# A change to a kernel

A Trainium2 kernel in raw Bass. Each change is traced through the code before it is run; then its result is given, and at the end why.

## The inputs

From the reference program:

~~~python
kernel_name = 'mk_seq_postln_d2_jaxref_r8_3ea232'
~~~

The reference program's inputs, by name, type and shape:

~~~text
L0_attn_x: float32 [4, 512, 256]
L0_attn_wq: float32 [256, 256]
L0_attn_wk: float32 [256, 64]
L0_attn_wv: float32 [256, 64]
L0_attn_wo: float32 [256, 256]
L0_attn_sink: float32 [1, 16, 1, 1]
L0_ffn_w_gate: int8 [256, 1024]
L0_ffn_w_up: int8 [256, 1024]
L0_ffn_w_down: int8 [1024, 256]
L0_ffn_s_gate: float32 [1024]
L0_ffn_s_up: float32 [1024]
L0_ffn_s_down: float32 [256]
L1_attn_w_qkv: float32 [768, 256]
L1_attn_b_qkv: float32 [768]
L1_attn_w_out: float32 [256, 256]
L1_attn_b_out: float32 [256]
L1_ffn_gate_w: float32 [16, 256]
L1_ffn_w1: bfloat16 [16, 176, 256]
L1_ffn_w2: bfloat16 [16, 256, 176]
L1_ffn_w3: bfloat16 [16, 176, 256]
L1_ffn_sw1: bfloat16 [352, 256]
L1_ffn_sw2: bfloat16 [256, 352]
L1_ffn_sw3: bfloat16 [352, 256]
~~~

## The kernel

This version passes the check below. Parts that the changes do not touch are left out, as marked.

~~~python
import numpy as np
import concourse.bass as bass
from concourse import mybir
from contextlib import ExitStack
F32, F32R, BF16 = mybir.dt.float32, mybir.dt.float32r, mybir.dt.bfloat16
I8, I32, U32 = mybir.dt.int8, mybir.dt.int32, mybir.dt.uint32
ALU = mybir.AluOpType
ACT = mybir.ActivationFunctionType
AX = mybir.AxisListType
P = 128
B, T, C = 4, 512, 256
NT, KC = T // P, C // P
H, HD = 16, 16
KVH0 = 4
HALF_WINDOW = 64
NG, GH = 4, 4
NQKV = (C + 2 * KVH0 * HD, 3 * C)
QKH = (H + KVH0, 2 * H)
INTER = 1024
NI = INTER // P
E, I = 16, 176
SHARED = 2
# ... lines 23 to 28 stand in the diff
SCALE = HD ** -0.5
MASKED = -1e30
STACK = 64
SHIFT = 3 * HD
PAIRS = H // 2
# ... lines 34 to 47 left out
    return [(q0, middle, q0 + HALF_WINDOW - kt * P, 1), (middle, q0 + n, 0, -1)]
PARTS = ([[(0, 0), (1, 192)], [(2, 0), (3, 256)]],
# ... lines 50 to 56 stand in the diff
MAX_HEADS = tuple([min(GH, 512 // query_tile_keys(l, t)[1]) for t in range(NT)] for l in (0, 1))
MAX_ITEMS = tuple([(t, j) for t in range(NT) for j in range(GH // MAX_HEADS[l][t])] for l in (0, 1))
# ... lines 59 to 61 left out
    def __init__(self, sem, per, primed=0, before=0):
        self.sem, self.per, self.primed, self.before = sem, per, primed, before
# ... lines 64 to 79 left out
def rotary_tables():
    half = HD // 2
    inv = (np.float32(1.0) / np.float32(10000.0) ** (np.arange(half, dtype=np.float32) / np.float32(half))).astype(np.float32)
    f = np.arange(T, dtype=np.float32)[:, None] * inv[None, :]
    c, s = np.cos(f).astype(np.float32), np.sin(f).astype(np.float32)
# ... lines 85 to 91 stand in the diff
    def sb(name, shape, dt=F32):
        return scope[-1].enter_context(nc.sbuf_tensor(name, shape, dt))
    def signal(name, per, primed=0):
        return Signal(ctx.enter_context(nc.semaphore(name)), per, primed)
# ... lines 96 to 103 stand in the diff
        ident_r = sb("ident_r", [P, P], F32R)
        ident_b = sb("ident_b", [P, P], BF16)
        band = sb("band", [P, 256], BF16)
        causal_q = sb("causal_q", [P, P], BF16)
        rot = sb("rot", [P, NT, 2, HD])
        carry = sb("carry", [P, 8])
        carry_p = sb("carry_p", [P, 2 * NG * 3])
        idle_b = sb("idle_b", [P, 512], BF16)
# ... lines 112 to 127 stand in the diff
        y_tmp = sb("y_tmp", [P, 2, C])
        gw_raw = sb("gw_raw", [P, KC, E])
# ... lines 130 to 141 left out
        su_sb = sb("su_sb", [P, NI])
        sd_sb = sb("sd_sb", [P, C])
# ... lines 144 to 150 stand in the diff
        wqkv_s, wo_s = [wqkv0_s, wqkv1_s], [wo0_s, wo1_s]
        attn_scope = ExitStack()
        scope.append(attn_scope)
        prob = sb("prob", [P, PROB_BUFS, GH, 512])
# ... lines 155 to 159 left out
        shift_row = sb("shift_row", [GH, 2, T], F32R)
# ... lines 161 to 181 left out
        w13_sb = sb("w13_sb", [P, NE, KC, 2 * I], F32R)
# ... lines 183 to 185 left out
        idxf = sb("idxf", [P, TT, 2])
        tsum = sb("tsum", [P, TT])
        topw_all = sb("topw_all", [P, TT, 2])
        slot_f = sb("slot_f", [P, TT, 2])
        slot = sb("slot", [P, TT, 2], U32)
        w2_sb = sb("w2_sb", [IH, NE, 2, C], F32R)
        y_all = sb("y_all", [P, TT, C])
# ... lines 193 to 200 left out
        pos_hot = sb("pos_hot", [P, TT, 2, E])
        past = sb("past", [P, NS, E])
# ... lines 203 to 215 stand in the diff
        scope.pop()
        phase2.close()
        def tile_of(buffer, width, l, t):
# ... lines 219 to 225 stand in the diff
            return tile_of(rot_s, QKH[l] * HD, l, t)
        HEAD_STEPS = NT + 2
        N1 = len(PARTS[1])
        HEAD_SLOT = NG + 2 - HEAD_STEPS // N1
        assert HEAD_STEPS % N1 == 0 and HEAD_SLOT >= NG
        w_in = [signal(f"w_in{i}", 0) for i in range(4)]
        consts_in = signal("consts_in", 0)
# ... lines 233 to 237 left out
        x0_in = signal("x0_in", 16)
# ... lines 239 to 247 left out
        sh_tr, sh_out = (staged(n, NG, NG) for n in ("sh_tr", "sh_out"))
        sh_row = [staged(f"sh_row{g}", 2 * 16, 2 * 16) for g in range(NG)]
        scored, exped = (staged(n, *[NG * GH * len(PARTS[l]) for l in (0, 1)]) for n in ("scored", "exped"))
# ... lines 251 to 262 left out
        zero_x = signal("zero_x", 0)
# ... lines 264 to 268 left out
        slotted, owned = signal("slotted", 0), signal("owned", 0)
        scattered = signal("scattered", 0)
        U = SHARED * TT
        xg_tr, xg_hi, xg_lo, sh_up, sh_silu, sh_h, sh_htr, sh_hhi, sh_hlo, sh_down, sh_y = (signal(n, 0) for n in (
            "xg_tr", "xg_hi", "xg_lo", "sh_up", "sh_silu", "sh_h", "sh_htr", "sh_hhi", "sh_hlo", "sh_down", "sh_y"))
        xs_in = [signal(f"xs_in{r}", 0) for r in range(4)]
# ... lines 275 to 283 stand in the diff
            raw = (wqkv0, wo0, wqkv1, wo1)
# ... lines 285 to 291 stand in the diff
                        sp.wait_ge(*sh_out[l].at(b, g + 1))
                        for parity in (0, 1):
                            sp.dma_start(qT[STACK * parity + SHIFT:STACK * parity + SHIFT + 1, 2 * g:2 * g + 2, :].bitcast(F32),
# ... lines 295 to 307 stand in the diff
                load(q, q)
            for m in range((NS - 4) // 4):
                for r in range(4):
# ... lines 311 to 316 stand in the diff
            sp.wait_ge(y_out.sem, 16 * B)
        @block.gpsimd
        def _(pool):
            n_made = [0]
            def then(ins):
# ... lines 322 to 327 stand in the diff
            pool.dma_start(wg_sb[:], w_gate.bitcast(I8).rearrange("(k p) n -> p k n", p=P)).then_inc(w_int8.sem, 16)
            pool.dma_start(wu_sb[:], w_up.bitcast(I8).rearrange("(k p) n -> p k n", p=P)).then_inc(w_int8.sem, 16)
            pool.dma_start(wd_sb[:], w_down.bitcast(I8).rearrange("(k p) n -> p k n", p=P)).then_inc(w_int8.sem, 16)
            then(pool.tensor_copy(ident_r[:], ident[:]))
            then(pool.memset(ident_b[:], 0.0))
            then(pool.affine_select(out=ident_b[:], in_=ident_b[:], compare_op=ALU.not_equal, fill=1.0, base=0,
                                    pattern=[[-1, P]], channel_multiplier=1))
            then(pool.memset(band[:], 0.0))
            then(pool.affine_select(out=band[:], in_=band[:], compare_op=ALU.is_ge, fill=MASKED, base=0,
                                    pattern=[[1, 256]], channel_multiplier=-1))
            then(pool.affine_select(out=band[:], in_=band[:], compare_op=ALU.is_ge, fill=MASKED, base=2 * HALF_WINDOW,
                                    pattern=[[-1, 256]], channel_multiplier=1))
            then(pool.memset(causal_q[:], 0.0))
            then(pool.affine_select(out=causal_q[:], in_=causal_q[:], compare_op=ALU.is_ge, fill=MASKED, base=0,
                                    pattern=[[-1, P]], channel_multiplier=1))
# ... lines 343 to 346 left out
            then(pool.memset(ones_b[:], 1.0))
            then(pool.memset(tri[:], 0.0))
            then(pool.affine_select(out=tri[:], in_=tri[:], compare_op=ALU.is_ge, fill=1.0, base=0,
                                    pattern=[[-1, P]], channel_multiplier=1))
            then(pool.iota(iota_s[:], pattern=[[P, NS]], base=0, channel_multiplier=0,
# ... lines 352 to 362 stand in the diff
            assert n_made[0] == MADE
            def project_rest(b, l, t):
                nh, kvh = QKH[l], (KVH0, H)[l]
# ... lines 366 to 369 left out
                pool.tensor_tensor(out=rot_c[:, 0:nh * HD].rearrange("p (h d) -> p h d", d=HD),
                                   in0=qkv_tile(l, t)[:, 0:nh * HD].rearrange("p (h d) -> p h d", d=HD),
                                   in1=cos, op=ALU.mult).then_inc(cosd[l].sem, 1)
# ... lines 373 to 378 left out
            def batch(b, last):
# ... lines 380 to 384 left out
                for l in (0, 1):
                    if l == 1:
                        for t in range(NT):
                            project_rest(b, 1, t)
                        if last:
                            pool.dma_start(w13_sb[:, E:NE, :, :], w13[:, E:NE, :, :]).then_inc(shared_in.sem, 16)
# ... lines 391 to 397 left out
                    for g in range(NG):
                        for p, part in enumerate(PARTS[l]):
                            buf = (g * len(PARTS[l]) + p) % PROB_BUFS
                            pool.wait_ge(*exped[l].at(b, (g * len(PARTS[l]) + p + 1) * GH))
                            c = (l * NG + g) * 3 + p
                            pool.tensor_tensor(out=carry_p[:, c:c + 1], in0=neg_half[:], in1=neg_half[:], op=ALU.add)
                            for kt, col in part:
                                q0, n = key_tile_queries(l, kt)
                                for lo_q, hi_q, base, sign in unseen(l, kt):
                                    sel = prob[:, buf, :, col + lo_q - q0:col + hi_q - q0]
                                    ins = pool.affine_select(out=sel, in_=sel, compare_op=ALU.is_ge, fill=0.0, base=base,
                                                             pattern=[[0, GH], [sign, hi_q - lo_q]], channel_multiplier=-sign)
# ... lines 410 to 412 left out
                    if l == 1 and last:
                        pool.wait_ge(*scored[1].at(b, NG * GH * len(PARTS[1])))
# ... lines 415 to 418 left out
                    if l == 0:
                        for m in range(NI):
                            pool.wait_ge(*f_hi.at(b, m + 1))
                            pool.tensor_tensor(out=fT[:, 1, m, :], in0=fuse_sb[:, m % 2, :],
                                               in1=fT[:, 0, m, :].bitcast(F32), op=ALU.subtract).then_inc(f_lo.sem, 1)
                        rstd_of(1)
            for k in range(HEAD_STEPS):
                head_step(0, k)
# ... lines 427 to 468 stand in the diff
            act.dma_start(bqkv_sb[:], b_qkv.partition_broadcast(P)).then_inc(consts_in.sem, 16)
            act.dma_start(bout_sb[:], b_out.partition_broadcast(P)).then_inc(consts_in.sem, 16)
            act.dma_start(gw_raw[:], gate_w.rearrange("(k p) e -> p k e", p=P)).then_inc(gw_in.sem, 16)
            dst = (wqkv_s[0], wo_s[0], wqkv_s[1], wo_s[1])
            def load_table(i, func):
                act.activation(table_out[:, i:i + 1], table_in[:], func)
            def weights_hi(i):
                act.wait_ge(w_in[i].sem, 16)
                act.activation(dst[i][:, 0, :, :], w_raw[i][:], ACT.Copy).then_inc(w_hi.sem, 1)
            act.wait_ge(start_dve.sem, 1)
# ... lines 479 to 485 stand in the diff
                act.activation(xT[:, 0, :, t * P:(t + 1) * P],
                               ps[:, bank0 + t % 2, 0:C].rearrange("p (k q) -> p k q", k=KC),
                               ACT.Copy).then_inc(hi[n].sem, 1)
            def logits_out(turn):
                act.wait_ge(*logits.at(turn, 1))
                act.activation(logit_all[:, turn * NT:(turn + 1) * NT, :], ps[:, 0, 0:NT * E].rearrange("p (t e) -> p t e", e=E), ACT.Copy).then_inc(logit_kept.sem, 1)
            def head_step(b, k):
                if k < NT:
                    split_hi(b, "x0", k, bank0=0)
                if 1 <= k <= NT:
                    act.wait_ge(*qkv[0].at(b, k))
                    act.activation(qkv_tile(0, k - 1), ps[:, 2, 0:NQKV[0]], ACT.Copy).then_inc(qkv_out[0].sem, 1)
            def stack(b, l, t):
                act.wait_ge(*roped[l].at(b, t + 1))
# ... lines 500 to 506 stand in the diff
                nk = QKH[l] - H
                k = rot_tile(l, t)[:, C:C + nk * HD].rearrange("p (h d) -> p h d", d=HD)
                if l == 1:
                    kd = k_st[:, :, 0:4 * HD].rearrange("p h (r d) -> p h r d", r=2)[:, :, :, 0:HD]
                    act.activation(kd, k.unsqueeze(2).to_broadcast([P, H, 2, HD]), ACT.Copy).then_inc(st_hi[l].sem, 1)
                else:
# ... lines 513 to 515 left out
                    act.activation(kk[:, :, :, 2 * HD:3 * HD], kb, ACT.Copy).then_inc(st_hi[l].sem, 1)
                if t >= 1:
                    stack_out(b, l, t - 1)
            def stack_out(b, l, t):
                act.wait_ge(*q_tr[l].at(b, t + 1))
                act.activation(qT[:, :, t * P:(t + 1) * P], ps[:, 2:4, :].rearrange("p a (n q) -> p (a n) q", q=P),
                               ACT.Copy).then_inc(q_out[l].sem, 1)
                n_blk = (KVH0, PAIRS)[l]
                act.wait_ge(*k_tr[l].at(b, t + 1))
                act.activation(kT[STACK:P, 1:2 * n_blk:2, t * P:(t + 1) * P],
                               ps[STACK:P, K_BANK[l]:K_BANK[l] + 2, :].rearrange("p a (n q) -> p (a n) q", q=P)[:, 0:n_blk, :],
                               ACT.Copy).then_inc(k_odd[l].sem, 1)
            def batch(b, last):
                def attention(l):
# ... lines 530 to 535 left out
                        stack_out(b, 1, NT - 1)
                    def shift_out(g):
# ... lines 538 to 548 stand in the diff
                            act.wait_ge(*o_tr[l].at(b, g))
                        act.activation(oT[:], ps[:, 6, :], ACT.Copy).then_inc(oT_out[l].sem, 1)
                    for s in range(NG + 2):
# ... lines 552 to 561 left out
                        for p in range(n_parts):
                            n = PART_COLS[l][p]
                            part = g * n_parts + p
                            if part >= PROB_BUFS:
                                act.wait_ge(*pv[l].at(b, part - PROB_BUFS + 1))
# ... lines 567 to 579 stand in the diff
                                    oT_copy(g - 1)
                            if l == 1 and s >= HEAD_SLOT and not last:
                                head_step(b + 1, (s - HEAD_SLOT) * N1 + p)
                    if l == 0:
                        load_table(0, ACT.Silu)
# ... lines 585 to 590 left out
                for m in range(NI):
# ... lines 592 to 594 left out
                    act.activation(gate_sb[:, m % 2, :], ps[:, m % 2, :], ACT.Silu,
                                   scale=sg_sb[:, m:m + 1]).then_inc(silued.sem, 1)
                    if m >= 1:
                        act.wait_ge(*fused.at(b, m))
                        act.activation(fT[:, 0, m - 1, :], fuse_sb[:, (m - 1) % 2, :], ACT.Copy).then_inc(f_hi.sem, 1)
                act.wait_ge(*fused.at(b, NI))
                act.activation(fT[:, 0, NI - 1, :], fuse_sb[:, (NI - 1) % 2, :], ACT.Copy).then_inc(f_hi.sem, 1)
# ... lines 602 to 617 left out
            act.activation(gw_s[:, 0, :, :], gw_raw[:], ACT.Copy).then_inc(gw_split.sem, 1)
# ... lines 619 to 624 left out
            act.wait_ge(*logit_kept.at(B - 1, 1))
            act.activation(score[:], logit_all[:], ACT.Exp, scale=-1.0).then_inc(exp_l.sem, 1)
            load_table(2, ACT.Silu)
            def shared_in_hi(t):
                act.wait_ge(xg_tr.sem, t + 1)
                act.activation(xgT[:, 0, :, t % 4 * P:(t % 4 + 1) * P],
                               ps[:, (2, 7)[t % 2], 0:C].rearrange("p (k q) -> p k q", k=KC), ACT.Copy).then_inc(xg_hi.sem, 1)
            shared_in_hi(0)
            shared_in_hi(1)
            for u in range(U + 1):
                if u % 2 == 0 and u // 2 + 2 < TT:
                    shared_in_hi(u // 2 + 2)
                if u < U:
                    act.wait_ge(sh_up.sem, u + 1)
                    act.activation(act_a[:, u % 2, :], ps[:, u % 2, 0:I], ACT.Silu).then_inc(sh_silu.sem, 1)
                if u >= 1:
                    act.wait_ge(sh_htr.sem, u)
# ... lines 642 to 647 stand in the diff
                    act.activation(xsT[:, r % 2, 0, :, :], ps[:, 3 + r % 2, 0:C].rearrange("p (k n) -> p k n", k=KC),
                                   ACT.Copy).then_inc(xs_hi.sem, 1)
# ... lines 650 to 652 left out
                if on(2):
                    act.wait_ge(e_htr.sem, q - 1)
# ... lines 655 to 665 stand in the diff
                dve.wait_ge(w_hi.sem, i + 1)
# ... lines 667 to 673 stand in the diff
                                  in0=ps[:, bank0 + t % 2, 0:C].rearrange("p (k q) -> p k q", k=KC),
                                  in1=xT[:, 0, :, t * P:(t + 1) * P].bitcast(F32),
                                  op=ALU.subtract).then_inc(lo[n].sem, 1)
            def rope(b, l, t):
# ... lines 678 to 691 left out
                dve.tensor_tensor(out=rot_tile(l, t), in0=rot_tile(l, t), in1=rot_c[:, 0:nh * HD],
                                  op=ALU.add).then_inc(roped[l].sem, 1)
            def stack(b, l, t):
                nk = QKH[l] - H
# ... lines 696 to 702 stand in the diff
                if l == 1:
                    dve.tensor_tensor(out=k_st[:, :, HD:2 * HD], in0=k, in1=k_st[:, :, 0:HD].bitcast(F32),
                                      op=ALU.subtract).then_inc(st_lo[l].sem, 1)
                else:
                    kk = k_st[:, 0:2 * KVH0, :].rearrange("p (h r) s -> p h r s", r=2)
                    dve.tensor_tensor(out=kk[:, :, :, HD:2 * HD], in0=k.unsqueeze(2).to_broadcast([P, KVH0, 2, HD]),
                                      in1=kk[:, :, :, 0:HD].bitcast(F32), op=ALU.subtract).then_inc(st_lo[l].sem, 1)
# ... lines 710 to 722 left out
            def batch(b, last):
                steps = [0]
                def then(ins, carrier=False):
                    steps[0] += 1
                    ins.then_inc(dve_step.sem, 1)
                    dve.wait_ge(*dve_step.at(b, steps[0]))
                    if carrier:
                        dve.memset(carry[:, 0:1], 0.0)
# ... lines 731 to 760 left out
                def attention(l):
# ... lines 762 to 790 left out
                    for s in range(NG + 2):
                        if s < NG:
                            for i, (t, j) in enumerate(MAX_ITEMS[l]):
# ... lines 794 to 797 left out
                                dve.tensor_reduce(out=negmax[:, t, s * GH + j * mh:s * GH + (j + 1) * mh],
                                                  in_=ps[:, k % 3, 0:mh * n].rearrange("p (h n) -> p h n", n=n),
                                                  axis=AX.X, op=ALU.max, negate=True).then_inc(maxed[l].sem, 1)
# ... lines 801 to 861 left out
            for s in (0, 1):
                ins = dve.tensor_tensor(out=hot_all[:, :, s, :], in0=iota_e[:].unsqueeze(1).to_broadcast([P, TT, E]),
# ... lines 864 to 866 left out
            dve.tensor_tensor(out=chosen[:], in0=hot_all[:, :, 0, :], in1=hot_all[:, :, 1, :], op=ALU.add).then_inc(counted.sem, 1)
# ... lines 868 to 877 left out
            after(dve.tensor_tensor(out=tile_inc[:], in0=tile_inc[:], in1=room[:].unsqueeze(2).to_broadcast([P, E, TT]), op=ALU.add))
            after(dve.tensor_tensor(out=pos[:], in0=ps[:, 5, 0:TT * E].rearrange("p (t e) -> p t e", e=E),
                                    in1=tile_inc[:].rearrange("p e t -> p t e"), op=ALU.add))
            for s in (0, 1):
                ins = dve.tensor_tensor(out=pos_hot[:, :, s, :], in0=pos[:], in1=hot_all[:, :, s, :], op=ALU.mult)
# ... lines 883 to 888 stand in the diff
            after(dve.tensor_reduce(out=owner_f[:], in_=past[:], axis=AX.X, op=ALU.add))
            dve.tensor_scalar(out=owner[:], in0=owner_f[:], scalar1=float(E - 1), scalar2=None, op0=ALU.min).then_inc(owned.sem, 1)
            def shared_in_lo(t):
                dve.wait_ge(xg_hi.sem, t + 1)
                dve.tensor_tensor(out=xgT[:, 1, :, t % 4 * P:(t % 4 + 1) * P],
                                  in0=ps[:, (2, 7)[t % 2], 0:C].rearrange("p (k q) -> p k q", k=KC),
                                  in1=xgT[:, 0, :, t % 4 * P:(t % 4 + 1) * P].bitcast(F32),
                                  op=ALU.subtract).then_inc(xg_lo.sem, 1)
            shared_in_lo(0)
            shared_in_lo(1)
            for u in range(U + 2):
                if u % 2 == 0 and u // 2 + 2 < TT:
                    shared_in_lo(u // 2 + 2)
                if u < U:
                    dve.wait_ge(sh_silu.sem, u + 1)
                    dve.tensor_tensor(out=h_sb[:, u % 2, :], in0=ps[:, u % 2, I:2 * I], in1=act_a[:, u % 2, :],
                                      op=ALU.mult).then_inc(sh_h.sem, 1)
                if 1 <= u <= U:
                    dve.wait_ge(sh_hhi.sem, u)
                    dve.tensor_tensor(out=hT[:, (u - 1) % 2, 1, :, :],
                                      in0=ps[0:IH, 3 + (u - 1) % 2, 0:2 * P].rearrange("p (k q) -> p k q", k=2),
                                      in1=hT[:, (u - 1) % 2, 0, :, :].bitcast(F32), op=ALU.subtract).then_inc(sh_hlo.sem, 1)
# ... lines 911 to 923 stand in the diff
                                      op=ALU.mult).then_inc(e_h.sem, 1)
                if on(2):
                    dve.wait_ge(e_hhi.sem, q - 1)
                    dve.tensor_tensor(out=hT[:, (r - 2) % 2, 1, :, :], in0=ps[0:IH, 5 + (r - 2) % 2, 0:2 * P].rearrange("p (k n) -> p k n", k=2),
                                      in1=hT[:, (r - 2) % 2, 0, :, :].bitcast(F32), op=ALU.subtract).then_inc(e_hlo.sem, 1)
                if on(3):
                    dve.wait_ge(e_down.sem, q - 2)
                    if not (isinstance(q, int) and q - 3 < 4):
                        dve.wait_ge(ys_kept[(r - 3) % 4].sem, before(3) * 16)
                    dve.tensor_copy(ys_sb[:, (r - 3) % 4, :], ps[:, (2, 7)[(r - 3) % 2], 0:C]).then_inc(e_y.sem, 1)
            run_steps(dve, vector_step)
            n_y = [0]
            def y_then(ins):
# ... lines 937 to 960 stand in the diff
            pe.wait_ge(w_lo.sem, 1)
# ... lines 962 to 996 left out
            def stack_tr(b, l, t):
# ... lines 998 to 1001 left out
                elif l == 0:
# ... lines 1003 to 1009 stand in the diff
                if t >= 1:
# ... lines 1011 to 1264 left out
            def tensor_step(q, r, on, before):
# ... lines 1266 to 1290 left out
                if on(3):
                    e = expert_of(q, 3)
                    pe.wait_ge(e_hlo.sem, q - 2)
                    if not (first and q < 5):
                        pe.wait_ge(e_y.sem, q - 4)
                    for part in (0, 1):
                        for k in (0, 1):
                            ins = pe.matmul(ps[:, (2, 7)[(r - 3) % 2], 0:C], hT[:, (r - 3) % 2, part, k, :], w2_sb[:, bass.ds(e, 1), k, :],
                                            start=(part + k == 0), stop=(part + k == 2))
                    ins.then_inc(e_down.sem, 1)
                steps_done.append(q)
            pe.wait_ge(owned.sem, 1)
            pe.wait_ge(w13_in.sem, 16 * E // 4)
# ... lines 1304 to 1318 stand in the diff
        "wo1": g["L1_attn_w_out"].T, "b_out": g["L1_attn_b_out"], "gate_w": g["L1_ffn_gate_w"].T,
        "rotary": rotary_tables(),
    }
    w1 = np.concatenate([g["L1_ffn_w1"], g["L1_ffn_sw1"].reshape(SHARED, I, C)])
    w3 = np.concatenate([g["L1_ffn_w3"], g["L1_ffn_sw3"].reshape(SHARED, I, C)])
# ... lines 1324 to 1338 left out
~~~

## The check

Each version is built for the chip and then run in the instruction-level simulator with its race detector on. The run must end, and the outputs must be finite and agree with the reference within bounds. A version can fail by a data race, a semaphore race, a deadlock, NaN or inf, wrong values, a read of memory that it has not written, or a refusal by the build. The simulator fills memory that was never written with NaN and refuses most reads of bytes that still belong to an earlier tile.

## Change 1, to the kernel above

~~~diff
--- before.py
+++ after.py
@@ -23,6 +23,7 @@
 NE = E + SHARED
 IH = I // 2
 TOK = B * T
+CX = C + 2
 TT = B * NT
 NS = (2 * TOK + E * (P - 1)) // P
 EPS = 1e-5
@@ -50,7 +51,6 @@
          [[(0, 0)], [(1, 0), (3, 384)], [(2, 0)]])
 PART_COLS = tuple([sum(key_tile_queries(l, kt)[1] for kt, _ in part) for part in PARTS[l]] for l in (0, 1))
 PROB_BUFS = 3
-BACK_BUFS = 6
 IDLE_HEAD, IDLE_TAIL, IDLE_FFN = 10, 4, 4
 PV_LAG = 6
 SHIFT_AT = 2
@@ -85,7 +85,7 @@
     cos = np.stack([c, c], -1).reshape(T, HD)
     sin = np.stack([-s, s], -1).reshape(T, HD)
     return np.ascontiguousarray(np.concatenate([cos, sin], 1))
-def build(nc, x, wqkv0, wo0, sink, sink_jg, w_gate, w_up, w_down, s_gate, s_up, s_down,
+def build(nc, x, wqkv0, wo0, sink, w_gate, w_up, w_down, s_gate, s_up, s_down,
           wqkv1, b_qkv, wo1, b_out, gate_w, w13, w2, rotary, out):
     ctx = ExitStack()
     scope = [ctx]
@@ -96,8 +96,8 @@
     def staged(name, *raises):
         sem = ctx.enter_context(nc.semaphore(name))
         return [Signal(sem, sum(raises), 0, sum(raises[:i])) for i in range(len(raises))]
-    xs_dram = nc.dram_tensor("slot_x", (NS * P, C), F32, kind="Internal").ap()
-    ys_dram = nc.dram_tensor("slot_y", (NS * P, C), F32, kind="Internal").ap()
+    xs_dram = nc.dram_tensor("slot_x", (NS * P, CX), F32, kind="Internal").ap()
+    ys_dram = nc.dram_tensor("token_y", (2 * TOK + 2 * NS * P, C), F32, kind="Internal").ap()
     with ctx:
         ps = ctx.enter_context(nc.psum_tensor("ps", [P, 8, 512], F32))
         ident = sb("ident", [P, P])
@@ -112,16 +112,16 @@
         table_in, table_out = sb("table_in", [P, 1]), sb("table_out", [P, 4])
         neg_half = sb("neg_half", [P, 1])
         sink4 = sb("sink4", [P, H])
-        neg_sink = sb("neg_sink", [GH, NG])
         iota_e = sb("iota_e", [P, E])
         zeros = sb("zeros", [P, C])
+        empty = sb("empty", [P, NS, 2])
         tri = sb("tri", [P, P], BF16)
         ones_b = sb("ones_b", [P, P], BF16)
         scan_keep = sb("scan_keep", [P, E, TT])
         ones_e = sb("ones_e", [P, E])
         iota_s = sb("iota_s", [P, NS])
         logit_all = sb("logit_all", [P, TT, E])
-        x_all = sb("x_all", [P, TT, C])
+        x_all = sb("x_all", [P, TT, CX])
         wo1_s = sb("wo1_s", [P, 2, KC, C], F32R)
         bout_sb = sb("bout_sb", [P, C])
         xT = sb("xT", [P, 2, KC, T], F32R)
@@ -144,7 +144,7 @@
         v_aug0 = sb("v_aug0", [P, NT, KVH0, 32])
         wqkv1_s = sb("wqkv1_s", [P, 2, KC, NQKV[1]], F32R)
         bqkv_sb = sb("bqkv_sb", [P, 3 * C])
-        q_st = sb("q_st", [P, H, STACK], F32R)
+        q_st = [sb(f"q_st{l}", [P, H, STACK], F32R) for l in (0, 1)]
         kT = sb("kT", [P, H, T], F32R)
         k_st = sb("k_st", [P, H, STACK], F32R)
         v_aug = [v_aug0, sb("v_aug1", [P, NT, H, 32])]
@@ -203,13 +203,15 @@
         owner_f = sb("owner_f", [P, NS])
         owner = sb("owner", [P, NS], I32)
         xgT = sb("xgT", [P, 2, KC, T], F32R)
-        xs_sb = sb("xs_sb", [P, 4, C])
+        xs_sb = sb("xs_sb", [P, 4, CX])
         xsT = sb("xsT", [P, 2, 2, KC, P], F32R)
         act_a = sb("act_a", [P, 2, I])
         h_sb = sb("h_sb", [P, 2, I])
         hT = sb("hT", [IH, 2, 2, 2, P], F32R)
         ys_sb = sb("ys_sb", [P, 4, C])
-        back = sb("back", [P, BACK_BUFS, 2, C])
+        diag_w = sb("diag_w", [P, TT, 2, P])
+        y_row = sb("y_row", [P, 8], U32)
+        shift2 = sb("shift2", [P, TT])
         mv2 = sb("mv2", [P, TT, 2])
         stats2 = sb("stats2", [P, TT, 6])
         rstd2 = sb("rstd2", [P, TT])
@@ -219,7 +221,7 @@
             o = (t if l == 0 else t % 2) * width
             return buffer[:, o:o + width]
         def x_tile(b, t):
-            return x_all[:, b * NT + t, :]
+            return x_all[:, b * NT + t, 0:C]
         def qkv_tile(l, t):
             return tile_of(qkv_sb, NQKV[l], l, t)
         def rot_tile(l, t):
@@ -275,9 +277,14 @@
         ys_kept = [signal(f"ys_kept{r}", 0) for r in range(4)]
         xs_tr, xs_hi, xs_lo, e_up, e_silu, e_h, e_htr, e_hhi, e_hlo, e_down, e_y = (
             signal(n, 0) for n in ("xs_tr", "xs_hi", "xs_lo", "e_up", "e_silu", "e_h", "e_htr", "e_hhi", "e_hlo", "e_down", "e_y"))
-        back_in = [signal(f"back_in{r}", 0) for r in range(BACK_BUFS)]
+        dst_put = signal("dst_put", 0)
+        diag_put = signal("diag_put", 0)
+        back_in = [signal(f"back_in{g}", 0) for g in range(B)]
         y_step = signal("y_step", 0)
-        y_var, y_rstd, y_norm, y_out = (signal(n, 0) for n in ("y_var", "y_rstd", "y_norm", "y_out"))
+        y_sum, y_var, y_rstd, y_shift, y_norm, y_out = (signal(n, 0) for n in ("y_sum", "y_var", "y_rstd", "y_shift", "y_norm", "y_out"))
+        empty_in = signal("empty_in", 0)
+        tok_in = signal("tok_in", 0)
+        back = w13_sb[:].rearrange("p e k n -> p (e k n)")[:, 0:TT * 2 * C].bitcast(F32).rearrange("p (t k c) -> p t k c", t=TT, k=2)
         block = ctx.enter_context(nc.Block())
         @block.sync
         def _(sp):
@@ -285,7 +292,7 @@
             for i in range(4):
                 sp.dma_start(w_raw[i][:], raw[i].rearrange("(k p) n -> p k n", p=P)).then_inc(w_in[i].sem, 16)
             x_tiles = x.rearrange("b (t p) c -> b p t c", p=P)
-            sp.dma_start(x_all[:, 0:NT, :], x_tiles[0]).then_inc(x0_in.sem, 16)
+            sp.dma_start(x_all[:, 0:NT, 0:C], x_tiles[0]).then_inc(x0_in.sem, 16)
             def batch(b, last):
                 for l in (0, 1):
                     for g in range(NG):
@@ -295,13 +302,14 @@
                                          shift_row[parity:GH:2, g % 2, :].bitcast(F32)).then_inc(sh_row[g][l].sem, 16)
                     if l == 0 and not last:
                         sp.wait_ge(*x0_in.at(b, 16))
-                        sp.dma_start(x_all[:, (b + 1) * NT:(b + 2) * NT, :], x_tiles[b + 1]).then_inc(x0_in.sem, 16)
+                        sp.dma_start(x_all[:, (b + 1) * NT:(b + 2) * NT, 0:C], x_tiles[b + 1]).then_inc(x0_in.sem, 16)
             for b in range(B - 1):
                 batch(b, False)
             batch(B - 1, True)
             def load(q, r):
                 if not (isinstance(q, int) and q < 4):
                     sp.wait_ge(xs_tr.sem, q - 3)
+                    sp.wait_ge(dst_put.sem, q - 3)
                 sp.dma_start(xs_sb[:, r, :], xs_dram.rearrange("(s p) c -> s p c", p=P)[q]).then_inc(xs_in[r].sem, 16)
             sp.wait_ge(scattered.sem, 16 * 2 * TT)
             for q in range(4):
@@ -311,6 +319,11 @@
                     load(m * 4 + (4 + r), r)
             for q in range(4 + (NS - 4) // 4 * 4, NS):
                 load(q, q % 4)
+            y_rows = ys_dram[0:2 * TOK, :].rearrange("(t p k) c -> p t k c", p=P, k=2)
+            for r in range(4):
+                sp.wait_ge(ys_kept[r].sem, 16 * len(range(r, NS, 4)))
+            for g in range(0, B, 2):
+                sp.dma_start(back[:, g * NT:(g + 1) * NT, :, :], y_rows[:, g * NT:(g + 1) * NT, :, :]).then_inc(back_in[g].sem, 16)
             for g in range(B):
                 sp.wait_ge(y_norm.sem, (g + 1) * NT)
                 sp.dma_start(out[g].rearrange("(t p) c -> p t c", p=P), y_all[:, g * NT:(g + 1) * NT, :]).then_inc(y_out.sem, 16)
@@ -322,6 +335,11 @@
                 n_made[0] += 1
                 ins.then_inc(made.sem, 1)
                 pool.wait_ge(made.sem, n_made[0])
+            pool.wait_ge(start_dve.sem, 1)
+            pool.iota(empty[:, :, 0], pattern=[[2 * P, NS]], base=2 * TOK, channel_multiplier=2,
+                      allow_small_or_imprecise_dtypes=True).then_inc(empty_in.sem, 1)
+            pool.iota(x_all[:, :, C], pattern=[[2 * P, TT]], base=0, channel_multiplier=2,
+                      allow_small_or_imprecise_dtypes=True).then_inc(tok_in.sem, 1)
             then(pool.memset(ident[:], 0.0))
             then(pool.affine_select(out=ident[:], in_=ident[:], compare_op=ALU.not_equal, fill=1.0, base=0,
                                     pattern=[[-1, P]], channel_multiplier=1))
@@ -352,11 +370,14 @@
                            allow_small_or_imprecise_dtypes=True))
             then(pool.iota(iota_e[:], pattern=[[1, E]], base=0, channel_multiplier=0,
                            allow_small_or_imprecise_dtypes=True))
-            pool.wait_ge(consts_in.sem, 8 * 16)
-            then(pool.tensor_scalar(out=neg_sink[:], in0=neg_sink[:], scalar1=-1.0 / SCALE, scalar2=None, op0=ALU.mult))
-            then(pool.memset(q_st[:].bitcast(F32), 0.0))
+            pool.wait_ge(consts_in.sem, 7 * 16)
+            then(pool.tensor_scalar(out=sink4[:], in0=sink4[:], scalar1=1.0 / SCALE, scalar2=None, op0=ALU.mult))
+            for l in (0, 1):
+                then(pool.memset(q_st[l][:].bitcast(F32), 0.0))
+            then(pool.tensor_copy(q_st[0][:, :, SHIFT + 1], sink4[:]))
+            then(pool.tensor_tensor(out=q_st[0][:, :, SHIFT + 2], in0=sink4[:], in1=q_st[0][:, :, SHIFT + 1].bitcast(F32), op=ALU.subtract))
             then(pool.memset(k_st[:].bitcast(F32), 0.0))
-            then(pool.memset(k_st[:, :, SHIFT:SHIFT + 1].bitcast(F32), 1.0))
+            then(pool.memset(k_st[:, :, SHIFT:SHIFT + 3].bitcast(F32), 1.0))
             for l in (0, 1):
                 then(pool.memset(v_aug[l][:], 0.0))
                 then(pool.memset(v_aug[l][:, :, :, HD:HD + 1], 1.0))
@@ -427,42 +448,30 @@
             for b in range(B - 1):
                 batch(b, False)
             batch(B - 1, True)
-            pool.wait_ge(zero_x.sem, 16)
+            pool.wait_ge(zero_x.sem, 32)
             pool.wait_ge(slotted.sem, 1)
+            pool.wait_ge(tok_in.sem, 1)
             for t in range(TT):
                 for k in (0, 1):
                     pool.indirect_dma_start(out=xs_dram, out_offset=bass.IndirectOffsetOnAxis(ap=slot[:, t, k:k + 1], axis=0),
                                             in_=x_all[:, t, :], in_offset=None).then_inc(scattered.sem, 16)
             def store(q, r):
                 pool.wait_ge(e_y.sem, q + 1)
-                pool.dma_start(ys_dram.rearrange("(s p) c -> s p c", p=P)[q], ys_sb[:, r, :]).then_inc(ys_kept[r].sem, 16)
+                pool.indirect_dma_start(out=ys_dram, out_offset=bass.IndirectOffsetOnAxis(ap=y_row[:, q % 8:q % 8 + 1], axis=0),
+                                        in_=ys_sb[:, r, :], in_offset=None).then_inc(ys_kept[r].sem, 16)
             for q in range(3):
                 store(q, q)
             for m in range((NS - 3) // 4):
                 for i in range(4):
                     store(m * 4 + (3 + i), (3 + i) % 4)
-            for r in range(4):
-                pool.wait_ge(ys_kept[r].sem, 16 * len(range(r, NS, 4)))
-            def rstd_of_pair(t):
+            for t in range(0, TT, 2):
                 pool.wait_ge(y_var.sem, t + 2)
                 pool.tensor_tensor(out=rstd2[:, t:t + 2], in0=mv2[:, t:t + 2, 1], in1=neg_half[:].to_broadcast([P, 2]),
                                    op=ALU.pow).then_inc(y_rstd.sem, 1)
-            for t in range(TT):
-                if t >= BACK_BUFS:
-                    pool.wait_ge(y_var.sem, t - BACK_BUFS + 1)
-                for k in (0, 1):
-                    pool.indirect_dma_start(out=back[:, t % BACK_BUFS, k, :], out_offset=None, in_=ys_dram,
-                                            in_offset=bass.IndirectOffsetOnAxis(ap=slot[:, t, k:k + 1], axis=0)
-                                            ).then_inc(back_in[t % BACK_BUFS].sem, 16)
-                if t >= 4 and t % 2 == 0:
-                    rstd_of_pair(t - 4)
-            rstd_of_pair(TT - 4)
-            rstd_of_pair(TT - 2)
         @block.scalar
         def _(act):
             act.dma_start(rot[:], rotary.rearrange("(t p) (a d) -> p t a d", p=P, a=2)).then_inc(consts_in.sem, 16)
             act.dma_start(sink4[:], sink.partition_broadcast(P)).then_inc(consts_in.sem, 16)
-            act.dma_start(neg_sink[:], sink_jg).then_inc(consts_in.sem, 16)
             act.dma_start(sg_sb[:], s_gate).then_inc(consts_in.sem, 16)
             act.dma_start(su_sb[:], s_up).then_inc(consts_in.sem, 16)
             act.dma_start(sd_sb[:], s_down.partition_broadcast(P)).then_inc(consts_in.sem, 16)
@@ -479,7 +488,9 @@
             load_table(3, ACT.Exp)
             weights_hi(0)
             act.wait_ge(start_dve.sem, 1)
-            act.dma_start(xs_dram.rearrange("(s p) c -> p s c", p=P), zeros[:].unsqueeze(1).to_broadcast([P, NS, C])
+            act.wait_ge(empty_in.sem, 1)
+            act.dma_start(xs_dram.rearrange("(s p) c -> p s c", p=P)[:, :, C:CX], empty[:]).then_inc(zero_x.sem, 16)
+            act.dma_start(xs_dram.rearrange("(s p) c -> p s c", p=P)[:, :, 0:C], zeros[:].unsqueeze(1).to_broadcast([P, NS, C])
                           ).then_inc(zero_x.sem, 16)
             def split_hi(b, n, t, bank0=6):
                 act.wait_ge(*tr[n].at(b, t + 1))
@@ -500,7 +511,7 @@
                 if t >= 1:
                     act.wait_ge(*q_tr[l].at(b, t))
                 q = rot_tile(l, t)[:, 0:C].rearrange("p (h d) -> p h d", d=HD)
-                act.activation(q_st[:, :, 0:2 * HD].rearrange("p h (r d) -> p h r d", r=2),
+                act.activation(q_st[l][:, :, 0:2 * HD].rearrange("p h (r d) -> p h r d", r=2),
                                q.unsqueeze(2).to_broadcast([P, H, 2, HD]), ACT.Copy).then_inc(st_hi[l].sem, 1)
                 if t >= 1:
                     act.wait_ge(*k_tr[l].at(b, t))
@@ -538,11 +549,7 @@
                         act.wait_ge(*sh_tr[l].at(b, g + 1))
                         if g >= 2:
                             act.wait_ge(*sh_row[g - 2][l].at(b, 2 * 16))
-                        if l == 0:
-                            act.activation(shift_row[:, g % 2, :], ps[0:GH, 7, :], ACT.Identity,
-                                           bias=neg_sink[:, g:g + 1]).then_inc(sh_out[l].sem, 1)
-                        else:
-                            act.activation(shift_row[:, g % 2, :], ps[0:GH, 7, :], ACT.Copy).then_inc(sh_out[l].sem, 1)
+                        act.activation(shift_row[:, g % 2, :], ps[0:GH, 7, :], ACT.Copy).then_inc(sh_out[l].sem, 1)
                     def oT_copy(g):
                         act.wait_ge(*pv[l].at(b, (g + 1) * n_parts))
                         if g >= 1:
@@ -567,13 +574,8 @@
                             for j in range(GH):
                                 i = part * GH + j
                                 act.wait_ge(*scored[l].at(b, i + 1))
-                                if l == 0:
-                                    h = g * GH + j
-                                    act.activation(prob[:, part % PROB_BUFS, j, 0:n], ps[:, 3 + i % 3, 0:n], ACT.Exp,
-                                                   bias=sink4[:, h:h + 1], scale=SCALE).then_inc(exped[l].sem, 1)
-                                else:
-                                    act.activation(prob[:, part % PROB_BUFS, j, 0:n], ps[:, 3 + i % 3, 0:n], ACT.Exp,
-                                                   scale=SCALE).then_inc(exped[l].sem, 1)
+                                act.activation(prob[:, part % PROB_BUFS, j, 0:n], ps[:, 3 + i % 3, 0:n], ACT.Exp,
+                                               scale=SCALE).then_inc(exped[l].sem, 1)
                                 if p == 0 and j == SHIFT_AT - 1 and s <= NG:
                                     shift_out(s - 1)
                                 if p == 1 and j == 1 and g >= 1:
@@ -642,6 +644,11 @@
                     act.activation(hT[:, (u - 1) % 2, 0, :, :],
                                    ps[0:IH, 3 + (u - 1) % 2, 0:2 * P].rearrange("p (k q) -> p k q", k=2),
                                    ACT.Copy).then_inc(sh_hhi.sem, 1)
+                if u < U:
+                    if u == 0:
+                        act.wait_ge(slotted.sem, 1)
+                    act.activation(diag_w[:, u // 2, u % 2, :], ident[:], ACT.Copy,
+                                   scale=topw_all[:, u // 2, u % 2:u % 2 + 1]).then_inc(diag_put.sem, 1)
             def scalar_step(q, r, on, before):
                 if on(0):
                     act.wait_ge(xs_tr.sem, q + 1)
@@ -655,11 +662,22 @@
                     act.activation(hT[:, (r - 2) % 2, 0, :, :], ps[0:IH, 5 + (r - 2) % 2, 0:2 * P].rearrange("p (k n) -> p k n", k=2),
                                    ACT.Copy).then_inc(e_hhi.sem, 1)
             run_steps(act, scalar_step)
+            y_rows = ys_dram[0:2 * TOK, :].rearrange("(t p k) c -> p t k c", p=P, k=2)
+            for r in range(4):
+                act.wait_ge(ys_kept[r].sem, 16 * len(range(r, NS, 4)))
+            for g in range(1, B, 2):
+                act.dma_start(back[:, g * NT:(g + 1) * NT, :, :], y_rows[:, g * NT:(g + 1) * NT, :, :]).then_inc(back_in[g].sem, 16)
+            load_table(3, ACT.Identity)
+            for t in range(TT):
+                act.wait_ge(y_shift.sem, t // 2 + 1)
+                act.activation(y_all[:, t, :], ps[:, t % 8, 0:C], ACT.Identity, bias=shift2[:, t:t + 1],
+                               scale=rstd2[:, t:t + 1]).then_inc(y_norm.sem, 1)
         @block.vector
         def _(dve):
             dst = (wqkv_s[0], wo_s[0], wqkv_s[1], wo_s[1])
             dve.memset(table_in[:], 0.0)
             dve.memset(idle_b[:], 0.0)
+            dve.memset(empty[:], 0.0)
             dve.memset(zeros[:], 0.0).then_inc(start_dve.sem, 1)
             dve.memset(kT[:].bitcast(F32), 0.0).then_inc(start_dve.sem, 1)
             def weights_lo(i):
@@ -667,7 +685,7 @@
                 dve.tensor_tensor(out=dst[i][:, 1, :, :], in0=w_raw[i][:], in1=dst[i][:, 0, :, :].bitcast(F32),
                                   op=ALU.subtract).then_inc(w_lo.sem, 1)
             weights_lo(0)
-            dve.wait_ge(consts_in.sem, 8 * 16)
+            dve.wait_ge(consts_in.sem, 7 * 16)
             def split_lo(b, n, t, bank0=6):
                 dve.wait_ge(*hi[n].at(b, t + 1))
                 dve.tensor_tensor(out=xT[:, 1, :, t * P:(t + 1) * P],
@@ -696,7 +714,7 @@
                 dve.wait_ge(*roped[l].at(b, t + 1))
                 dve.wait_ge(*st_hi[l].at(b, 2 * t + 1))
                 q = rot_tile(l, t)[:, 0:C].rearrange("p (h d) -> p h d", d=HD)
-                dve.tensor_tensor(out=q_st[:, :, 2 * HD:3 * HD], in0=q, in1=q_st[:, :, 0:HD].bitcast(F32),
+                dve.tensor_tensor(out=q_st[l][:, :, 2 * HD:3 * HD], in0=q, in1=q_st[l][:, :, 0:HD].bitcast(F32),
                                   op=ALU.subtract).then_inc(st_lo[l].sem, 1)
                 dve.wait_ge(*st_hi[l].at(b, 2 * t + 2))
                 k = rot_tile(l, t)[:, C:C + nk * HD].rearrange("p (h d) -> p h d", d=HD)
@@ -883,6 +901,7 @@
                 if s:
                     after(ins)
             after(dve.tensor_reduce(out=slot_f[:], in_=pos_hot[:], axis=AX.X, op=ALU.add))
+            dve.tensor_copy(x_all[:, :, C + 1], idxf[:, :, 0])
             dve.tensor_copy(slot[:], slot_f[:]).then_inc(slotted.sem, 1)
             after(dve.tensor_tensor(out=past[:], in0=iota_s[:].unsqueeze(2).to_broadcast([P, NS, E]),
                                     in1=room_inc[:].unsqueeze(1).to_broadcast([P, NS, E]), op=ALU.is_ge))
@@ -911,13 +930,15 @@
                 if u >= 3 and u % 2 == 1:
                     t = (u - 3) // 2
                     dve.wait_ge(sh_down.sem, t + 1)
-                    dve.tensor_tensor(out=y_all[:, t, :], in0=ps[:, 5 + t % 2, 0:C], in1=x_all[:, t, :],
+                    dve.tensor_tensor(out=y_all[:, t, :], in0=ps[:, 5 + t % 2, 0:C], in1=x_all[:, t, 0:C],
                                       op=ALU.add).then_inc(sh_y.sem, 1)
             def vector_step(q, r, on, before):
                 if on(0):
                     dve.wait_ge(xs_hi.sem, q + 1)
                     dve.tensor_tensor(out=xsT[:, r % 2, 1, :, :], in0=ps[:, 3 + r % 2, 0:C].rearrange("p (k n) -> p k n", k=KC),
                                       in1=xsT[:, r % 2, 0, :, :].bitcast(F32), op=ALU.subtract).then_inc(xs_lo.sem, 1)
+                    dve.scalar_tensor_tensor(out=y_row[:, q % 8:q % 8 + 1], in0=xs_sb[:, r, C + 1:C + 2], scalar=owner_f[:, q:q + 1],
+                                             in1=xs_sb[:, r, C:C + 1], op0=ALU.not_equal, op1=ALU.add).then_inc(dst_put.sem, 1)
                 if on(1):
                     dve.wait_ge(e_silu.sem, q)
                     dve.tensor_tensor(out=h_sb[:, (r - 1) % 2, :], in0=ps[:, (r - 1) % 2, I:2 * I], in1=act_a[:, (r - 1) % 2, :],
@@ -937,24 +958,16 @@
                 n_y[0] += 1
                 ins.then_inc(y_step.sem, 1)
                 dve.wait_ge(y_step.sem, n_y[0])
-            def finish(t):
-                dve.wait_ge(y_rstd.sem, t // 2 + 1)
-                dve.tensor_scalar(out=y_all[:, t, :], in0=y_all[:, t, :], scalar1=mv2[:, t, 0:1], scalar2=rstd2[:, t:t + 1],
-                                  op0=ALU.subtract, op1=ALU.mult).then_inc(y_norm.sem, 1)
             for t in range(TT):
-                dve.wait_ge(back_in[t % BACK_BUFS].sem, 32 * (t // BACK_BUFS + 1))
-                for k in (0, 1):
-                    y_then(dve.scalar_tensor_tensor(out=y_all[:, t, :], in0=back[:, t % BACK_BUFS, k, :], scalar=topw_all[:, t, k:k + 1],
-                                                    in1=y_all[:, t, :], op0=ALU.mult, op1=ALU.add))
-                y_then(dve.bn_stats(out=stats2[:, t, :], in_=y_all[:, t, :]))
+                dve.wait_ge(y_sum.sem, t + 1)
+                y_then(dve.bn_stats(out=stats2[:, t, :], in_=ps[:, t % 8, 0:C]))
                 y_then(dve.bn_aggr(out=mv2[:, t, :], in_=stats2[:, t, :]))
                 dve.tensor_scalar(out=mv2[:, t, 1:2], in0=mv2[:, t, 1:2], scalar1=EPS, scalar2=None,
                                   op0=ALU.add).then_inc(y_var.sem, 1)
-                if t >= 5 and t % 2:
-                    finish(t - 5)
-                    finish(t - 4)
-            for t in range(TT - 4, TT):
-                finish(t)
+                for pair in ([t // 2 - 1] if t % 2 and t >= 3 else []) + ([t // 2] if t == TT - 1 else []):
+                    dve.wait_ge(y_rstd.sem, pair + 1)
+                    dve.scalar_tensor_tensor(out=shift2[:, 2 * pair:2 * pair + 2], in0=mv2[:, 2 * pair:2 * pair + 2, 0], scalar=-1.0,
+                                             in1=rstd2[:, 2 * pair:2 * pair + 2], op0=ALU.mult, op1=ALU.mult).then_inc(y_shift.sem, 1)
         @block.tensor
         def _(pe):
             pe.wait_ge(made.sem, 2)
@@ -1003,7 +1016,7 @@
                     pe.wait_ge(*qkv_out[0].at(b, NT))
                 for n in range(PAIRS):
                     ins = pe.matmul(ps[:, 2 + n // 4, (n % 4) * P:(n % 4 + 1) * P],
-                                    q_st[:, 2 * n:2 * n + 2, :].rearrange("p h s -> p (h s)"), ident_r[:],
+                                    q_st[l][:, 2 * n:2 * n + 2, :].rearrange("p h s -> p (h s)"), ident_r[:],
                                     start=True, stop=True)
                 ins.then_inc(q_tr[l].sem, 1)
                 pe.wait_ge(*st_lo[l].at(b, 2 * t + 2))
@@ -1304,15 +1317,25 @@
             pe.wait_ge(w2_in.sem, 16 * E // 4)
             pe.wait_ge(sh_y.sem, TT)
             run_steps(pe, tensor_step)
-MADE = 27
-_INPUTS = ("x", "wqkv0", "wo0", "sink", "sink_jg", "w_gate", "w_up", "w_down", "s_gate", "s_up", "s_down",
+            pe.wait_ge(diag_put.sem, 2 * TT)
+            pe.wait_ge(e_y.sem, NS)
+            for t in range(TT):
+                if t >= 8:
+                    pe.wait_ge(y_norm.sem, t - 7)
+                pe.matmul(ps[:, t % 8, 0:C], ident[:], y_all[:, t, :], start=True, stop=False)
+                if t % NT == 0:
+                    pe.wait_ge(back_in[t // NT].sem, 16)
+                pe.matmul(ps[:, t % 8, 0:C], diag_w[:, t, 0, :], back[:, t, 0, :], start=False, stop=False)
+                pe.matmul(ps[:, t % 8, 0:C], diag_w[:, t, 1, :], back[:, t, 1, :], start=False, stop=True).then_inc(y_sum.sem, 1)
+MADE = 30
+_INPUTS = ("x", "wqkv0", "wo0", "sink", "w_gate", "w_up", "w_down", "s_gate", "s_up", "s_down",
            "wqkv1", "b_qkv", "wo1", "b_out", "gate_w", "w13", "w2", "rotary")
 def lay_out(inputs):
     g = {n: np.asarray(v) for n, v in inputs.items()}
     a = {
         "x": g["L0_attn_x"],
         "wqkv0": np.concatenate([g["L0_attn_wq"], g["L0_attn_wk"], g["L0_attn_wv"]], 1),
-        "wo0": g["L0_attn_wo"], "sink": g["L0_attn_sink"].reshape(H), "sink_jg": g["L0_attn_sink"].reshape(NG, GH).T,
+        "wo0": g["L0_attn_wo"], "sink": g["L0_attn_sink"].reshape(H),
         "w_gate": np.ascontiguousarray(g["L0_ffn_w_gate"]).view(np.int32), "w_up": np.ascontiguousarray(g["L0_ffn_w_up"]).view(np.int32), "w_down": np.ascontiguousarray(g["L0_ffn_w_down"]).view(np.int32),
         "s_gate": g["L0_ffn_s_gate"].reshape(NI, P).T, "s_up": g["L0_ffn_s_up"].reshape(NI, P).T, "s_down": g["L0_ffn_s_down"],
         "wqkv1": g["L1_attn_w_qkv"].T, "b_qkv": g["L1_attn_b_qkv"],
~~~

### Trace

1. The diff in order.
   - CX = C+2 = 258 is added; BACK_BUFS, sink_jg and neg_sink are removed.
   - slot_x rows become CX wide; ys_dram becomes token_y with 2*TOK + 2*NS*P rows.
   - SBUF: `empty`, `diag_w`, `y_row`, `shift2` are new; x_all and xs_sb widen; q_st becomes two buffers; `back` becomes a view of w13_sb.
   - Semaphores: dst_put, diag_put, back_in[B], y_sum, y_shift, empty_in, tok_in.
   - SP: x loads go to columns 0:C, `load` waits dst_put, and back loads are added for even g.
   - Pool: two iotas, sink columns in q_st[0], zero_x 32, a scatter by y_row, the gather loop removed.
   - ACT: 7 constant DMAs, a second zero_x DMA, plain Exp, diag_w, odd back loads, the final Identity.
   - DVE: memset of empty, x_all column C+1, y_row, bn_stats from PSUM, shift2.
   - PE: q_st[l], final matmuls in banks t%8. MADE becomes 30.

2. Do the start-up counts agree? consts_in now gets rot, sink4, sg, su, sd, bqkv, bout: seven, and both printed waits use 7*16. `then` calls on Pool: 27 less two (neg_sink, one q_st memset) plus five (sink4, two memsets, copy, subtract) gives 30 = MADE. The new iotas do not use `then`, so `pe.wait_ge(made.sem, 2)` still means ident is complete.

3. Is `empty` complete before its DMA? DVE runs memset(empty), then memset(zeros) with start_dve. The DVE queue is strict FIFO. Pool waits start_dve 1, writes column 0 and raises empty_in; ACT waits empty_in. Column 1 is zero. The two DMAs cover columns C:CX and 0:C of all 47*128 rows, raise zero_x to 32, and Pool waits 32 before scattering. Every byte of slot_x is written before a load.

4. Do the x_all columns race? Input loads write 0:C, the iota writes C, DVE writes C+1, and x_tile reads 0:C: disjoint bytes. The scatter reads all 258, after tok_in (iota) and slotted. `dve.tensor_copy(x_all[:, :, C + 1], ...)` stands directly before the slot copy that raises slotted on the same FIFO engine, so it closes.

5. Is y_row the right row? Column C of token t*128+p is 2*(t*128+p). Column C+1 is the first expert. `(in0 != owner_f) + in1` gives 2*token for the first choice and 2*token+1 for the second. Empty rows give 4096 + 256s + 2p plus 0 or 1; with s=46, p=127 the top is 4096+11776+254+1 = 16127, below 4096+12032 = 16128. No duplicates arise, which the Trainium skill's DMA page requires of a scatter's indices. Each token's two rows are written once each, by two distinct experts.

6. Are xs_sb and y_row reused too early? DVE reads xs_sb after xs_hi q+1, which follows xs_tr and thereby the load. Load q waits dst_put q-3, so the read of tile q-4 is done. At q=4 that is 1; at q=46 it is 43. Store q waits e_y q+1, raised at step q+3, after y_row of step q. y_row repeats after 8: step q+7 waits ys_kept for tile q before its ys_sb copy, and step q+8 comes later. The definition of r in run_steps is left out; the neighbouring lines use it congruent to q modulo 4.

7. Does `back` overwrite live weights? w13_sb has 18*2*352 = 12672 words per partition; back takes 16*2*256 = 8192. Both SP and ACT wait for all four ys_kept totals: r=0..2 twelve stores (192), r=3 eleven (176). Every store follows e_y, hence the last w13 matmul. Rows "(t p k)" match 2*(t*128+p)+k. Each back_in[g] gets a single DMA and PE waits 16 at t=0,4,8,12. This closes.

8. Is diag_w right? ident scaled per partition by topw is a diagonal, and lhsT.T @ back gives topw[p]*back[p]. ACT waits slotted at u=0; DVE raised it before shared_in_lo, on which sh_up depends, so no cycle. The count 32 = 2*TT. The lines that normalise topw_all are left out. Copy is in every table set, by the Trainium skill's ScalarE page.

9. Are the final PSUM banks free? PE waits sh_y TT, diag_put 32, e_y 47. The last e_y follows all DVE reads of banks 0 to 7, and ACT's reads precede those. Matmul flags: start on the first of three, one group per bank. For t=8, `y_norm >= 1` covers bank 0's ACT read, and bn_stats precedes that through y_shift.

10. Can the tail deadlock? PE t=8 needs y_norm 1, which needs y_shift 1, issued by DVE at t=3 after y_rstd 1, after y_var 2; DVE t=3 needs y_sum 4. PE t=15 needs y_norm 8, pair 3, DVE t=9, y_sum 10: fine. At t=15 DVE issues pairs 6 and 7, giving y_shift 8. y_norm reaches 16 and SP's output waits 4, 8, 12, 16 are met. The rewrite of y_all by ACT follows PE's read through y_sum, y_var, y_rstd, y_shift.

11. Is the tail's arithmetic equal? shift2 = -mean*rstd and out = rstd*y + shift2. mv2 and rstd2 are covered by y_step and y_rstd. bn_stats has one PSUM input, which is legal.

12. Does the sink change alter layer 0? Before, -sink/SCALE in the shift and bias sink cancelled. Now hi+lo sink/SCALE sit in stacked columns 49, 50 against ones in k_st. Whether the maximum includes them or not, the term is constant per row and cancels in the softmax. q_st[1] has zeros there, so layer 1 is unaffected. Later writes to q_st[l] reach only columns 0:48. Other readers of sink4, if any, would be in left-out lines.

13. Space: phase 2 gains 16384 for diag_w, loses 12288 for back, and adds small buffers; q_st adds 4096. The total cannot be formed. diag_w is written only after attention has finished.

14. Forecast: no fault found. The riskiest access is the back DMA over w13_sb, closed by the waits for all ys_kept totals. Remaining doubt lies in space and left-out lines.

Verdict before the run: it passes the check (chance of passing: 79 in 100).

### Result

The version passed the check. It also gave the right result on a Trainium2 chip.

## Why change 1 passed

A near version failed with a data race:

~~~text
RaceCondition: Single-core race (core 0)
WRITE(token_y) without proper synchronization with prior op WRITE(token_y) that updates ys_kept0 to 32, but this WRITE only waited on ys_kept0 >= 16. Both are SDMA packets (numbered per (queue, engine) ring, over the whole run, in the order their producers registered them): prior is packet #49 on SWDGE queue 0 (qPoolDynamic) engine 8; current is packet #51 on SWDGE queue 0 (qPoolDynamic) engine 8: same ring (engine 8), but no packet from #49 up to (not including) #51 carries DMB or WB, and a bit on the later packet itself orders nothing before it. Remedy: DMB or WB on the earlier packet (or on [cut]
[cut]
~~~

From that version to this one (the hunks that bear on the fault; 2 others are left out):

~~~diff
--- before.py
+++ after.py
@@ -98,5 +98,5 @@
         return [Signal(sem, sum(raises), 0, sum(raises[:i])) for i in range(len(raises))]
     xs_dram = nc.dram_tensor("slot_x", (NS * P, CX), F32, kind="Internal").ap()
-    ys_dram = nc.dram_tensor("token_y", (2 * TOK + 2 * P, C), F32, kind="Internal").ap()
+    ys_dram = nc.dram_tensor("token_y", (2 * TOK + 2 * NS * P, C), F32, kind="Internal").ap()
     with ctx:
         ps = ctx.enter_context(nc.psum_tensor("ps", [P, 8, 512], F32))
@@ -114,5 +114,6 @@
         sink4 = sb("sink4", [P, H])
         iota_e = sb("iota_e", [P, E])
-        empty = sb("empty", [P, CX])
+        zeros = sb("zeros", [P, C])
+        empty = sb("empty", [P, NS, 2])
         tri = sb("tri", [P, P], BF16)
         ones_b = sb("ones_b", [P, P], BF16)
@@ -336,5 +337,5 @@
                 pool.wait_ge(made.sem, n_made[0])
             pool.wait_ge(start_dve.sem, 1)
-            pool.iota(empty[:, C:C + 1], pattern=[[0, 1]], base=2 * TOK, channel_multiplier=2,
+            pool.iota(empty[:, :, 0], pattern=[[2 * P, NS]], base=2 * TOK, channel_multiplier=2,
                       allow_small_or_imprecise_dtypes=True).then_inc(empty_in.sem, 1)
             pool.iota(x_all[:, :, C], pattern=[[2 * P, TT]], base=0, channel_multiplier=2,
@@ -487,6 +488,8 @@
             load_table(3, ACT.Exp)
             weights_hi(0)
+            act.wait_ge(start_dve.sem, 1)
             act.wait_ge(empty_in.sem, 1)
-            act.dma_start(xs_dram.rearrange("(s p) c -> p s c", p=P), empty[:].unsqueeze(1).to_broadcast([P, NS, CX])
+            act.dma_start(xs_dram.rearrange("(s p) c -> p s c", p=P)[:, :, C:CX], empty[:]).then_inc(zero_x.sem, 16)
+            act.dma_start(xs_dram.rearrange("(s p) c -> p s c", p=P)[:, :, 0:C], zeros[:].unsqueeze(1).to_broadcast([P, NS, C])
                           ).then_inc(zero_x.sem, 16)
             def split_hi(b, n, t, bank0=6):
~~~

The place most easily broken is the scatter of expert outputs into token_y. `load` fetches whole 128-row slot tiles, so empty slots carry a row number too, and `store` writes them. Here `pool.iota(empty[:, :, 0], pattern=[[2 * P, NS]], base=2 * TOK, channel_multiplier=2` gives slot tile s, partition p row 4096 + 256s + 2p. With 0 or 1 added the top is 16127, inside the 16128 rows of `2 * TOK + 2 * NS * P`. No row is named by two stores, so stores in flight together need no order.

The near version had `pattern=[[0, 1]]`, one `empty` column broadcast over all NS tiles, and 4352 rows: each partition's empty slots in every tile went to the same spare pair of rows. The message reports WRITE(token_y) against WRITE(token_y), the later having waited only for ys_kept0 >= 16 while the earlier raises it to 32. Since each store raises its own semaphore by 16, the earlier is likely store 4 and the later one of stores 5 to 7; the message names no tile.

The deciding rule is the message's, and the Trainium skill's DMA page agrees: sharing a ring does not order two DMAs' writes. The message looks for a barrier bit (DMB or WB) on the earlier packets and finds none; the ordering that the page gives a kernel author is a wait for the earlier DMA's completion semaphore. The older kernel stored tile q to its own rows `[q]`. The near version on a chip: not run.

The trace in hindsight. The forecast was right. Step 5 decided it: its 4096 + 256s + 2p, top 16127 below 16128, recounts and makes rows distinct across tiles. It cited distinct indices only within one scatter and did not ask about two stores in flight, the risk the near version shows; the last step named the `back` DMA instead. Step 12 guesses at the softmax and at the maximum, in left-out lines; steps 6 and 8 lean on the unprinted r and topw_all. The pass settles space, the sink change and these for the simulator, and the right result was also seen on a chip.

To carry over. When a kernel turns plain stores into scatters by computed row, work out where padding rows go, and check that no two stores that can be in flight together name the same row.
